# A change to a kernel

A Trainium2 kernel in raw Bass. Each change is traced through the code before it is run; then its result is given, and at the end why.

## The inputs

From the reference program:

~~~python
kernel_name = 'mk_adaln_d2_jaxref_r4_5eec66'
~~~

The reference program's inputs, by name, type and shape:

~~~text
L0_attn_x: float32 [16, 512, 256]
L0_attn_W_ret: float32 [256, 256]
L0_attn_b_ret: float32 [256]
L0_attn_ln1_scale: float32 [256]
L0_attn_ln1_bias: float32 [256]
L0_attn_W1: float32 [256, 1024]
L0_attn_b1: float32 [1024]
L0_attn_W2: float32 [1024, 256]
L0_attn_b2: float32 [256]
L0_attn_ln2_scale: float32 [256]
L0_attn_ln2_bias: float32 [256]
L0_ffn_W_r: float32 [256, 256]
L0_ffn_W_k: float32 [256, 256]
L0_ffn_W_v: float32 [256, 256]
L0_ffn_mu_r: float32 [256]
L0_ffn_mu_k: float32 [256]
L0_c: float32 [16, 256]
L0_wmod: float32 [256, 1536]
L1_attn_w_qkv: float32 [256, 768]
L1_attn_w_out: float32 [256, 256]
L1_ffn_Wq: float32 [256, 256]
L1_ffn_bq: float32 [256]
L1_ffn_Wk: float32 [256, 256]
L1_ffn_bk: float32 [256]
L1_ffn_Wv: float32 [256, 256]
L1_ffn_bv: float32 [256]
L1_ffn_Wo: float32 [256, 256]
L1_ffn_bo: float32 [256]
L1_ffn_router_w: float32 [256, 1]
L1_ffn_router_b: float32 [1]
L1_ffn_W1: float32 [4, 256, 1024]
L1_ffn_b1: float32 [4, 1024]
L1_ffn_W2: float32 [4, 1024, 256]
L1_ffn_b2: float32 [4, 256]
L1_ffn_ln1_g: float32 [256]
L1_ffn_ln1_b: float32 [256]
L1_ffn_ln2_g: float32 [256]
L1_ffn_ln2_b: float32 [256]
L1_c: float32 [16, 256]
L1_wmod: float32 [256, 1536]
~~~

## The kernel

This version passes the check below. Parts that the changes do not touch are left out, as marked.

~~~python
import concourse.bass as bass
from concourse import mybir
from concourse.alu_op_type import AluOpType as ALU
from contextlib import ExitStack
F32 = mybir.dt.float32
BF16 = mybir.dt.bfloat16
ACT = mybir.ActivationFunctionType
AX = mybir.AxisListType
P = 128
C = 256
CB = C // P
T = 512
# ... lines 13 to 16 left out
NH = 16
HD = C // NH
EPS = 1e-5
KS = 3 * 2 * HD
# ... lines 21 to 797 left out
def attention_phase(nc, k, tag, causal):
    with ExitStack() as ctx:
# ... lines 800 to 808 left out
        KX = KS + 2
# ... lines 810 to 812 left out
        ks = [sb(f"ks{i}", [P, NH, T], BF16) for i in range(2)]
# ... lines 814 to 821 left out
        one = sb("one", [P, 1])
# ... lines 823 to 828 left out
        ones_done, k_ones, v_exp = sem("ones_done"), sem("k_ones"), sem("v_exp")
# ... lines 830 to 841 left out
                order += [("S", n) for n in tiles_of(u) if not last]
# ... lines 843 to 868 left out
        seen = lambda qt: (qt + 1) * P if causal else T
        def load_stack(engine, b, p, g, stack):
            dst, first, which = (qs[p], 0, Q_PARTS) if stack == "q" else (ks[p], CB, K_PARTS)
# ... lines 872 to 876 left out
        def _(sp):
# ... lines 878 to 882 left out
            def load_maxima(b, p):
                sp.wait_ge(mrow_done, b + 1)
                for n in range(2):
                    sp.dma_start(qs[p][KS + n:KS + n + 1, :, :].rearrange("o h t -> o (h t)"), mrow[:, n, :]
# ... lines 887 to 907 left out
            load_maxima(0, 0)
            step(0, 0)
            step(1, 1)
            with sp.Fori(1, half_B - 1) as i:
                for p in range(2):
                    step(2 * i + p, p)
            step(B - 2, 0, last_two=True)
            step(B - 1, 1, last_two=True, last=True)
            sp.wait_ge(att_stored, 16 * B)
        @block.tensor
        def _(pe):
            def scores_by_queries(b, i, p, n):
                h, qt = divmod(n, J)
                if n % (G4 * J) == 0:
                    pe.wait_ge(stack_loaded[p][h // G4], 16 * LOADS * (i + 1))
                wait_for_bank(pe, b - 1, False, ("S", n))
                m = bank(b - 1, False, ("S", n))
                out = psS[:, m, 0:seen(qt)]
                last = nc.tensor.matmul(out, qs[p][0:KS, h, qt * P:(qt + 1) * P], ks[p][0:KS, h, 0:seen(qt)],
                                        start=True, stop=not causal)
                if causal:
                    last = nc.tensor.matmul(psS[:, m, qt * P:(qt + 1) * P], k.ident_bf[:], k.mask_bf[:],
                                            start=False, stop=True)
                last.then_inc(s_done, 1)
            def transpose_maxima(b):
                pe.wait_ge(max_done, J * NH * (b + 1))
                wait_for_bank(pe, b - 1, False, ("M", 0))
                m = bank(b - 1, False, ("M", 0))
                for j in range(J):
                    last = nc.tensor.transpose(psS[0:NH, m, j * P:(j + 1) * P], mx[:, j, :], k.ident[:])
                last.then_inc(mT_done, 1)
            def scores_by_keys(b, p, u, pr):
                g, kt = divmod(u, J)
                pe.wait_ge(exp_done, 2 * U * b + max(2 * u + pr - 1, 0))
                for n in range(2):
                    h = G4 * g + 2 * pr + n
                    last = nc.tensor.matmul(psT[:, pr, n, first_q(kt):T], ks[p][0:KX, h, kt * P:(kt + 1) * P],
                                            qs[p][0:KX, h, first_q(kt):T], start=True, stop=not causal)
                    if causal:
                        last = nc.tensor.matmul(psT[:, pr, n, kt * P:(kt + 1) * P], k.mask_bf[:], k.ident_bf[:],
                                                start=False, stop=True)
                last.then_inc(st_done, 1)
            def values(b, p, u, heads):
                g, kt = divmod(u, J)
                if heads[0] == 0:
                    pe.wait_ge(exp_done, 2 * U * b + 2 * u + 2)
                    if u == 0:
                        pe.wait_ge(v_exp, b + 1)
                    if kt == 0:
                        pe.wait_ge(evac_done, GR * b + g)
                for n in heads:
                    last = nc.tensor.matmul(psO[VW * n:VW * (n + 1), first_q(kt):T], vp[p][:, kt, G4 * g + n, :],
                                            pT[:, u % 2, n, first_q(kt):T], start=(kt == 0), stop=(kt == J - 1))
                if heads[-1] == G4 - 1:
                    last.then_inc(pv_done, 1)
            def transpose_outputs(b, g, last_step):
                pe.wait_ge(evac_done, GR * b + g + 1)
                wait_for_bank(pe, b, last_step, ("O", g))
                m = bank(b, last_step, ("O", g))
                for j in range(J):
                    last = nc.tensor.transpose(psS[:, m, j * P:(j + 1) * P], o_sb[:, j * P:(j + 1) * P], k.ident[:])
                last.then_inc(oT_done, 1)
            VALUES_OF = {2: (0, 1), 3: (2, 3)}
            PARTS = 2 + len(VALUES_OF)
            made = lambda part, all_: min((0, 2, 3, 4, all_)[part], all_)
            def step(b, i, p, last=False):
                for u in range(U):
                    ahead = [] if last else list(tiles_of(u))
                    if u == 0:
                        pe.wait_ge(m_loaded[p], 32 * (i + 1))
                    for part in range(PARTS):
                        if part < 2:
                            scores_by_keys(b, p, u, part)
                        elif u > 0:
                            values(b, p, u - 1, VALUES_OF[part])
                        for n in ahead[made(part, len(ahead)):made(part + 1, len(ahead))]:
                            scores_by_queries(b + 1, i + p, 1 - p, n)
                        if part == 1 and u == SPREAD and not last:
                            transpose_maxima(b + 1)
                    if u in OUT_AFTER:
# ... lines 988 to 997 stand in the diff
                for p in range(2):
                    step(2 * i + p, i, p)
            step(B - 2, half_B - 1, 0)
            step(B - 1, half_B - 1, 1, last=True)
        @block.scalar
        def _(act):
            def exponentials(b, u, pairs):
                kt = u % J
                for pr in pairs:
                    act.wait_ge(st_done, 2 * U * b + 2 * u + pr + 1)
                    if pr == 0:
                        act.wait_ge(pv_done, U * b + max(u - 1, 0))
                    nc.scalar.activation(pT[:, u % 2, 2 * pr:2 * pr + 2, first_q(kt):T], psT[:, pr, :, first_q(kt):T],
                                         ACT.Exp, scale=HD ** -0.5).then_inc(exp_done, 1)
            def read_outputs(b, g):
                act.wait_ge(pv_done, U * b + J * (g + 1))
                act.wait_ge(oT_done, GR * b + g)
                nc.scalar.activation(o_sb[:], psO[:], ACT.Copy).then_inc(evac_done, 1)
            def negate_maxima(b, i, p):
                if i is not None:
                    act.wait_ge(m_loaded[p], 32 * (i + 1))
                act.wait_ge(mT_done, b + 1)
                nc.scalar.activation(mrow[:, 0, :], psS[0:NH, bank(b - 1, False, ("M", 0)), :], ACT.Copy, scale=-1.0).then_inc(mhi_done, 1)
            def step(b, i, p, last=False):
                for u in range(U):
                    exponentials(b, u, (0,))
                    if u == SPREAD and not last:
                        negate_maxima(b + 1, i, p)
                    exponentials(b, u, (1,))
                    if u % J == 0 and u > 0:
                        read_outputs(b, u // J - 1)
                read_outputs(b, GR - 1)
            for g in range(GR):
                load_stack(act, 0, 0, g, "k")
            negate_maxima(0, None, None)
            step(0, 0, 0)
            step(1, 0, 1)
            with act.Fori(1, half_B - 1) as i:
                for p in range(2):
                    step(2 * i + p, i, p)
            step(B - 2, half_B - 1, 0)
            step(B - 1, half_B - 1, 1, last=True)
        @block.vector
        def _(dve):
            def maxima(b, tiles):
                for n in tiles:
                    h, qt = divmod(n, J)
                    if n == 0:
                        dve.wait_ge(mT_done, b)
                    dve.wait_ge(s_done, J * NH * b + n + 1)
                    nc.vector.reduce_max(mx[:, qt, h:h + 1], psS[:, bank(b - 1, False, ("S", n)), 0:seen(qt)], axis=AX.X
                                         ).then_inc(max_done, 1)
            def second_part(b):
                dve.wait_ge(mhi_done, b + 1)
                nc.vector.scalar_tensor_tensor(mrow[:, 1, :], psS[0:NH, bank(b - 1, False, ("M", 0)), :], -1.0, mrow[:, 0, :],
                                               ALU.mult, ALU.subtract).then_inc(mrow_done, 1)
            def normalize(b, g, last_step):
                heads = psS[:, bank(b, last_step, ("O", g)), :].rearrange("p (j h e) -> p j h e", j=J, e=VW)
                dve.wait_ge(oT_done, GR * b + g + 1)
                if not (isinstance(b, int) and b == g == 0):
                    dve.wait_ge(att_done, GR * b + g)
                nc.vector.reciprocal(rec[:], heads[:, :, :, HD]).then_inc(rec_done, 1)
                dve.wait_ge(rec_done, GR * b + g + 1)
                if g == 0:
                    dve.wait_ge(att_stored, 16 * b)
                out = att[:].rearrange("p j (h e) -> p j h e", e=HD)[:, :, G4 * g:G4 * (g + 1), :]
                nc.vector.tensor_tensor(out, heads[:, :, :, 0:HD], rec[:].unsqueeze(3).to_broadcast([P, J, G4, HD]),
                                        ALU.mult).then_inc(att_done, 1)
            def step(b, last=False):
                for u in range(U):
                    if not last:
                        maxima(b + 1, tiles_of(u))
                    if u == SPREAD and not last:
                        second_part(b + 1)
# ... lines 1072 to 1080 stand in the diff
            step(1)
            with dve.Fori(1, half_B - 1) as i:
                for p in range(2):
                    step(2 * i + p)
            step(B - 2)
            step(B - 1, last=True)
        @block.gpsimd
        def _(pool):
            def expand_v(b, i, p):
                pool.wait_ge(v_loaded[p], 16 * (i + 1))
                heads = vd[p][:].rearrange("p j (h e) -> p j h e", e=HD)
                nc.gpsimd.tensor_tensor(vp[p][:, :, :, 0:HD], heads, one[:].unsqueeze(2).unsqueeze(3).to_broadcast(
                    [P, J, NH, HD]), ALU.mult).then_inc(v_exp, 1)
            def step(b, i, p, last=False):
                if not last:
                    pool.wait_ge(pv_done, U * b)
                    expand_v(b + 1, i + p, 1 - p)
# ... lines 1098 to 1103 stand in the diff
            step(1, 0, 1)
            with pool.Fori(1, half_B - 1) as i:
                for p in range(2):
                    step(2 * i + p, i, p)
            step(B - 2, half_B - 1, 0)
            step(B - 1, half_B - 1, 1, last=True)
def output_and_qkv_phase(nc, k, d):
    with ExitStack() as ctx:
        sb = lambda n, s, t=F32: ctx.enter_context(nc.sbuf_tensor("mid_" + n, s, t))
        sem = lambda n: nc.alloc_semaphore("mid_" + n)
        ps = lambda n, s: ctx.enter_context(nc.psum_tensor("mid_" + n, s, F32))
        B = k.B
        NB = 2 * CB
        wo, wq, wk, wv = sb("wo", [P, CB, C]), sb("wq", [P, CB, C]), sb("wk", [P, CB, C]), sb("wv", [P, CB, C])
        bv = sb("bv", [P, C])
        gate = sb("gate", [P, C])
        att = sb("att", [P, J, C])
        aT = sb("aT", [P, CB, T])
        y = sb("y", [P, J, C])
        z = sb("z", [P, J, C])
        hT = [sb(f"hT{i}", [P, CB, T]) for i in range(2)]
        rest = sb("rest", [P, 2, T])
        parts = [sb(f"parts{i}", [P, 3, NB, T], BF16) for i in range(2)]
        v = [sb(f"v{i}", [P, J, C]) for i in range(2)]
        ln = Norm(nc, ctx, "mid_ln")
        psA, psY, psV = ps("psA", [P, CB, T]), ps("psY", [P, J, C]), ps("psV", [P, J, C])
        psQ = ps("psQ", [P, 2, T])
        weights, gate_loaded, att_loaded = sem("weights"), sem("gate_loaded"), sem("att_loaded")
        aT_ps, aT_done, y_done, yg_done, x_done = sem("aT_ps"), sem("aT_done"), sem("y_done"), sem("yg_done"), sem("x_done")
        z_done, zT_done, hT_done, q_done = sem("z_done"), sem("zT_done"), sem("hT_done"), sem("q_done")
        hi_done, rest_done, mid_done, lo_done = sem("hi_done"), sem("rest_done"), sem("mid_done"), sem("lo_done")
        v_done, vb_done = sem("v_done"), sem("vb_done")
        v_stored = [sem(f"v_stored{i}") for i in range(2)]
        parts_stored = [sem(f"parts_stored{i}") for i in range(2)]
        block = ctx.enter_context(nc.Block())
        rounds = B // 2
        bias = lambda n: col(k, "bq" if n < CB else "bk", n % CB)
        @block.sync
        def _(sp):
            for ap, src in ((wo, "w_out"), (wq, "Wq"), (wk, "Wk"), (wv, "Wv")):
                sp.dma_start(ap[:], d[src].rearrange("(k p) n -> p k n", p=P)).then_inc(weights, 16)
            sp.dma_start(bv[:], d["rows"][ROWS.index("bv")].partition_broadcast(P)).then_inc(weights, 16)
            def load(b):
                if not (isinstance(b, int) and b == 0):
                    sp.wait_ge(yg_done, b)
                sp.dma_start(gate[:], k.mrows_dram[2, b].partition_broadcast(P)).then_inc(gate_loaded, 16)
                sp.dma_start(att[:], k.att_dram[b]).then_inc(att_loaded, 16)
            def store(b, p):
                sp.wait_ge(vb_done, b + 1)
                sp.dma_start(k.v_dram[b], v[p][:]).then_inc(v_stored[p], 16)
                sp.wait_ge(mid_done, NB * b + NB)
                sp.wait_ge(lo_done, NB * b + NB)
                sp.dma_start(k.parts_dram[b].rearrange("s n p t -> p s n t"), parts[p][:]).then_inc(parts_stored[p], 16)
            load(0)
            load(1)
            load(2)
            with sp.Fori(0, rounds - 2) as i:
                for p in range(2):
                    load(2 * i + p + 3)
                    store(2 * i + p, p)
            load(B - 1)
            store(B - 4, 0)
            store(B - 3, 1)
            store(B - 2, 0)
            store(B - 1, 1)
            for p in range(2):
                sp.wait_ge(v_stored[p], 16 * rounds)
                sp.wait_ge(parts_stored[p], 16 * rounds)
        @block.tensor
        def _(pe):
            def transpose_attention(b):
                pe.wait_ge(att_loaded, 16 * b + 16)
                if not (isinstance(b, int) and b == 0):
                    pe.wait_ge(aT_done, b)
                if not (isinstance(b, int) and b < 2):
                    pe.wait_ge(hT_done, b)
                to_channels(nc, k, psA, att).then_inc(aT_ps, 1)
            def project_out(b):
                pe.wait_ge(aT_done, b + 1)
                if not (isinstance(b, int) and b == 0):
                    pe.wait_ge(yg_done, b)
# ... lines 1185 to 1354 left out
        before, ones = sb("before", [P, P]), sb("ones", [P, P])
# ... lines 1356 to 1988 left out
        np.float32(10000.0), np.arange(0, HD, 2, dtype=np.float32)[None, :] / np.float32(HD))
# ... lines 1990 to 2025 left out
~~~

## The check

Each version is built for the chip and then run in the instruction-level simulator with its race detector on. The run must end, and the outputs must be finite and agree with the reference within bounds. A version can fail by a data race, a semaphore race, a deadlock, NaN or inf, wrong values, a read of memory that it has not written, or a refusal by the build. The simulator fills memory that was never written with NaN and refuses most reads of bytes that still belong to an earlier tile. The race detector takes semaphore waits and drains, with what follows from them, as order. Queue order serves between TensorE's matmuls and transposes, except in the row-tile case below; on another engine it does not order a compute instruction's write after an earlier compute instruction's read, whatever the distance. It also counts as data races, when nothing orders them, two engines on one PSUM bank and 32-partition quadrant, reads included; two matmuls from different row tiles of one tiling mode into one bank and quadrant; and two Pool instructions in which different Q7 cores both read or both write the same 16 partitions, the cores being counted from each operand's start partition. A wait on an engine's compute instruction covers its earlier compute instructions. Most reads of SBUF or PSUM bytes last written under another tensor's name are refused, padding included.

## Change 1, to the kernel above

~~~diff
--- before.py
+++ after.py
@@ -988,10 +988,10 @@
                         transpose_outputs(b, OUT_AFTER[u], last)
                 values(b, p, U - 1, range(G4))
                 transpose_outputs(b, GR - 1, last)
-            pe.wait_ge(k_ones, 1)
             for n in range(NH * J):
                 scores_by_queries(0, 0, 0, n)
             transpose_maxima(0)
+            pe.wait_ge(k_ones, 1)
             step(0, 0, 0)
             step(1, 0, 1)
             with pe.Fori(1, half_B - 1) as i:
@@ -1072,9 +1072,6 @@
                     if u in OUT_AFTER:
                         normalize(b, OUT_AFTER[u], last)
                 normalize(b, GR - 1, last)
-            for p in range(2):
-                last = nc.vector.memset(ks[p][KS:KX, :, :], 1.0)
-            last.then_inc(k_ones, 1)
             maxima(0, range(NH * J))
             second_part(0)
             step(0)
@@ -1098,6 +1095,9 @@
             for p in range(2):
                 nc.gpsimd.memset(vp[p][:, :, :, HD:VW], 1.0)
             nc.gpsimd.memset(one[:], 1.0).then_inc(ones_done, 1)
+            for p in range(2):
+                last = nc.gpsimd.memset(ks[p][KS:KX, :, :], 1.0)
+            last.then_inc(k_ones, 1)
             pool.wait_ge(ones_done, 1)
             expand_v(0, 0, 0)
             step(0, 0, 0)
~~~

### Trace

1. The hunks, in order.
- Hunk 1 (TensorE): `pe.wait_ge(k_ones, 1)` moves from before the batch-0 `scores_by_queries` loop to after `transpose_maxima(0)`. It touches `k_ones` and the reads of `ks`.
- Hunk 2 (VectorE): the two memsets of `ks[p][KS:KX, :, :]` and the increment of `k_ones` are removed.
- Hunk 3 (GpSimd): the same two memsets and the increment are added after the memset of `one`, before `pool.wait_ge(ones_done, 1)`.

2. Shapes. HD = 256 // 16 = 16, KS = 3·2·16 = 96, KX = 98. The memset covers partitions 96 and 97, with 16 × 512 = 8192 bf16 elements (16 KiB) each. The start partition 96 is a quadrant start. The operand is SBUF, which GpSimd may write. The name `ks{p}` is unchanged and no space grows.

3. Does TensorE read the ones before the moved wait? `scores_by_queries` reads `qs[p][0:KS, ...]` and `ks[p][0:KS, h, 0:seen(qt)]`, partitions 0 to 95, for n = 0 up to NH·J − 1. `transpose_maxima(0)` reads `mx` and `k.ident`. Neither touches partitions 96 or 97 of `ks`. The first read of `ks[p][0:KX, ...]` is in `scores_by_keys`, called from `step(0, 0, 0)`, which follows the wait. The read of `ks[1]` comes in `step(1, 0, 1)`, later again. The wait still stands ahead of every reader.

4. Does one increment cover both memsets? `k_ones` rises 0 → 1 once, on the `ks[1]` memset. The check states that a wait on an engine's compute instruction covers its earlier compute instructions, so `ks[0]` is covered. One increment and one wait leave no ambiguity on `k_ones`. GpSimd issues the memsets with no wait ahead of them in the printed lines, so no cycle forms.

5. Waits lost with the VectorE block: none, it held only memsets and an increment. VectorE now begins at `maxima(0, ...)` with `dve.wait_ge(s_done, ... n + 1)`, which guards its PSUM read directly. The body of `load_stack` is left out; the readers' slice `0:KS` marks the loaded rows as 0 to 95, disjoint from the ones.

6. Neighbours on GpSimd. The queue now holds:
- a: memset `vp[0][:, :, :, HD:VW]`, b: the same on `vp[1]`, 128 partitions from 0;
- c: memset `one[:]`, 128 partitions, increments `ones_done`;
- d: memset `ks[0][96:98]`, e: memset `ks[1][96:98]`, increments `k_ones`;
- `pool.wait_ge(ones_done, 1)`, then `expand_v(0, 0, 0)`.
No wait stands between c and d. The Trainium skill, "GPSIMD Engine Reference", warns that consecutive Pool instructions are no barrier between Q7 cores: each core starts the next instruction when its own share is done.

7. Which cores write partitions 96 to 111? The check counts cores from each operand's start partition. In a, b and c the start is 0, so partitions 96–111 fall to core 96 / 16 = 6. In d and e the start is 96, so partitions 96 and 97 fall to core 0. The check counts as a data race two Pool instructions in which different cores both write the same 16 partitions. The rule speaks of partitions, not bytes, so the different tensors (`one`, `vp`, `ks`) do not separate them. Is there an order between c and d? The only wait on `ones_done` comes after e. Nothing is a wait or drain between them. Core 6 in c and core 0 in d write the group 96–111 unordered. The same holds for a and b against d and e. Between d and e both use core 0, so that pair is clean.

8. The following instruction. `expand_v(0, 0, 0)` writes `vp[0][:, :, :, 0:HD]` on 128 partitions, core 6 on 96–111. Its waits are `ones_done` ≥ 1, which covers c and earlier only, and `v_loaded[0]` ≥ 16, a DMA completion. GpSimd never waits on `k_ones`. So d and e are also unordered against this write: a second pair of the same kind. The read of `one` stays covered by `ones_done`.

9. Later trips. The ones are written once. `expand_v(2, ...)` in `step(1, 0, 1)` follows `pv_done` ≥ U, which follows TensorE's wait on `k_ones`, so later writes are ordered. `expand_v(1, ...)` waits `pv_done` ≥ 0, which orders nothing, and repeats the finding of step 8.

10. Weighing. The moved wait, the semaphore count and the operand legality close. The core conflict of step 7 is met first, at memset d in the first attention phase, and has no ordering on any schedule; step 8 follows it. A build refusal of a Pool write starting at partition 96 is not indicated by any printed line. The forecast is a data race between Q7 cores on partitions 96–111.

Verdict before the run: it fails with a data race (chance of passing: 12 in 100).

### Result

The version failed with a data race.

~~~text
RaceCondition: Serialization hazard (Pool instruction with Q7 core 6 writing SBUF partitions 96-111 then Pool instruction with Q7 core 0 writing SBUF partitions 96-111): the earlier instruction is Pool instruction #410 and engine Pool is only synchronized with Pool instructions through #407 when the current instruction issues; two Q7 cores both reading, or both writing, the same 16 SBUF partitions at the same time can corrupt data and hang the Pool engine (seen on trn2 hardware). Make the Pool engine wait for the earlier instruction's completion before it issues the current one.
Earlier instruction:
I-8897 :  PL Memset out=[dt.float32@causal_one_set:[[1, 128], [1, 1]]] mode=Const constant=1065353216  update:S[causal_ones_done]++1
Current instruction:
I-8898 :  PL Memset out=[dt.bfloat16@causal_ks0_set+786432:[[8192, 2], [1, 8192]]] mode=Const constant=16256 
~~~

## Trying a fix

Step 7 found it: #410 is the memset of `one` on core 6, and the current instruction is the `ks0` memset on core 0, both on partitions 96-111. Step 8's pair with `expand_v(0, 0, 0)` needs its own wait, on `k_ones`.

~~~diff
--- before.py
+++ after.py
@@ -1096,8 +1096,9 @@
                 nc.gpsimd.memset(vp[p][:, :, :, HD:VW], 1.0)
             nc.gpsimd.memset(one[:], 1.0).then_inc(ones_done, 1)
+            pool.wait_ge(ones_done, 1)
             for p in range(2):
                 last = nc.gpsimd.memset(ks[p][KS:KX, :, :], 1.0)
             last.then_inc(k_ones, 1)
-            pool.wait_ge(ones_done, 1)
+            pool.wait_ge(k_ones, 1)
             expand_v(0, 0, 0)
             step(0, 0, 0)
~~~

The `ones_done` wait orders the `vp` and `one` memsets before the `ks` memsets, and the `k_ones` wait orders both of those before every `expand_v`. The two `ks` memsets share core 0. Each wait follows its own increment on the same queue, so neither deadlocks, and no count or space changes. The remaining risk is a hidden fault in left-out lines, such as the bodies of the loads; it weighs little. Chance of passing: 93 in 100.

The patched version passed the check.

The pass confirms that both waits together close the fault; the `k_ones` wait was not tested alone, and the patched version was not run on a chip. The patch cures it with real completion waits and keeps the whole change. It gives up the overlap of the `ks` memsets with the Pool work on either side.

## Why change 1 failed

The deciding rule comes from the check: two Pool instructions may not both write one group of 16 partitions from different Q7 cores without order, the cores being counted from each operand's start partition. Before the change the `ks` memsets ran on VectorE, and every printed Pool write started at partition 0, so a given group always fell to the same core.

The message reports corruption and hangs seen on trn2.

The trace in hindsight. Step 7 decided it. The result settles step 10's doubt: the build accepts a Pool write starting at partition 96. Step 8's second fault, the `ks` memsets against `expand_v(0, 0, 0)`, was not run separately; the patched version does not have it, since Pool waits for `k_ones` first. Step 7's clean verdict on d and e holds in the run: the patched version has no wait between them and passed. Step 5 inferred the loaded rows with most of `load_stack` left out: only its first lines are printed. Steps 8 and 9 assumed the left-out loads behind `v_loaded` carry no order, and step 10's "first attention phase" was a guess.

To carry over. When an instruction moves onto GpSimd, count its Q7 cores from each operand's start partition and compare them with the Pool instructions before and after it. Where different cores both read or both write the same 16 partitions, even of different tensors, look for a wait or drain on Pool between the two that orders the later one after the earlier one's completion.
